# LayerNorm inverse standard deviation moved from ScalarE and VectorE to a GpSimd power operation

A Trainium2 kernel in raw Bass, reviewed for correctness before it was run.

## The reference

~~~python
import numpy as np
import jax
import jax.numpy as jnp
def _softmax(x, axis=-1):
    return jax.nn.softmax(x, axis=axis)
def _gelu(x):
    return jax.nn.gelu(x, approximate=True)
def _silu(x):
    return jax.nn.silu(x)
def _sigmoid(x):
    return jax.nn.sigmoid(x)
def _layernorm(x, axis=-1, eps=1e-05):
    m = jnp.mean(x, axis=axis, keepdims=True)
    v = jnp.var(x, axis=axis, keepdims=True)
    return (x - m) / jnp.sqrt(v + eps)
def _scatter_add(tgt, idx, src, axis=0):
    return tgt.at[idx].add(src)
def _segment_sum(src, seg, n):
    return jax.ops.segment_sum(src, seg, n)
kernel_name = 'mk_adj_resnorm_d1_adj_r2_853fbe'
def setup_inputs(seed: int=0):
    np.random.seed(seed)
    _w = jnp.asarray
    def _rec_inputs():
        import jax
        import jax.numpy as jnp
        _gk = jax.random.key(seed)
        x = -0.000929 + 1 * jax.random.normal(jax.random.fold_in(_gk, 1), (8192, 64), jnp.float32)
        _a = jax.random.bernoulli(jax.random.fold_in(_gk, 2), 0.00195312, (8192, 8192))
        _a = jnp.logical_or(_a, jnp.swapaxes(_a, -1, -2))
        _a = jnp.logical_or(_a, jnp.eye(8192, dtype=bool))
        _af = _a.astype(jnp.float32)
        _af = _af * jax.random.uniform(jax.random.fold_in(_gk, 3), (8192, 8192), jnp.float32, 0.05, 1)
        adj = _af
        return (x, adj)
    x, adj = _rec_inputs()
    def _L0_gnn_setup():
        import jax, jax.numpy as jnp
        import numpy as np
        P_DROP = 0.1
        key = jax.random.key(seed)
        k1, k2, k3 = jax.random.split(key, 3)
        N, D = (8192, 64)
        x = jax.random.normal(k1, (N, D), dtype=jnp.float32)
        adj = jax.random.uniform(k2, (N, N), dtype=jnp.float32)
        u = jax.random.uniform(k3, (N, D), dtype=jnp.float32)
        return {'x': x, 'adj': adj, 'u': u}
    _L0_gnn_all = _L0_gnn_setup()
    _L0_gnn_in = {k: v for k, v in _L0_gnn_all.items() if k in ('u',)}
    del _L0_gnn_all
    return {'x': x, 'adj': adj, 'L0_gnn_u': _L0_gnn_in['u']}
def reference(x, adj, L0_gnn_u):
    import jax
    import jax.numpy as jnp
    def _L0_gnn_ref(x, adj, u):
        import jax, jax.numpy as jnp
        import numpy as np
        P_DROP = 0.1
        keep = (u >= P_DROP).astype(x.dtype)
        x_drop = x * keep / (1.0 - P_DROP)
        return jnp.matmul(adj, x_drop)
    x = _layernorm(x + _L0_gnn_ref(x, adj, L0_gnn_u), axis=-1)
    return x
_drawn_inputs = setup_inputs
def setup_inputs(seed=0):
    import zlib
    import numpy as np
    out = dict(_drawn_inputs(seed))
    spreads = {}
    factors = {}
    for name, (base, spread) in spreads.items():
        noise = np.random.default_rng([zlib.crc32(name.encode()), seed]).standard_normal(out[name].shape)
        drawn = base * np.exp(spread * noise) if base else spread * noise
        out[name] = jnp.asarray(drawn.astype(out[name].dtype))
    for name, factor in factors.items():
        out[name] = (out[name] * factor).astype(out[name].dtype)
    return out
~~~

## The kernel before

This version passed the check below.

~~~python
from contextlib import ExitStack
import concourse.bass as bass
from concourse import mybir
P = 128
N = 8192
D = 64
CHUNKS = N // P
BANK = 512
HALVES = 2
BLOCK = HALVES * BANK
BLOCKS = N // BLOCK
CHUNKS_PER_BLOCK = BLOCK // P
CHUNKS_PER_HALF = CHUNKS_PER_BLOCK // HALVES
K_PER_PIECE = 2
K_PER_HALF_PIECE = 4
PIECE = K_PER_PIECE * BLOCK
PIECES = CHUNKS // K_PER_PIECE
LAST = BLOCKS * PIECES
SLOTS = 8
SPLITS = 4
GROUPS = PIECES // SLOTS
FINE_PIECES = 2
PARTS = 2
PART = PIECE // PARTS
DMA = 16
P_DROP = 0.1
EPS = 1e-5
def dropout_matmul_layernorm(nc, x, u, adj, out):
    fp32 = mybir.dt.float32
    fp32r = mybir.dt.float32r
    ALU = mybir.AluOpType
    ACT = mybir.ActivationFunctionType
    x_dram = x.rearrange("(p c) d -> p (c d)", p=P)
    u_dram = u.rearrange("(p c) d -> p (c d)", p=P)
    out_dram = out.rearrange("(p c) d -> p (c d)", p=P)
    with ExitStack() as ctx:
        def sbuf(name, shape, dt=fp32):
            return ctx.enter_context(nc.sbuf_tensor(name, shape, dt))
        def psum(name, shape):
            return ctx.enter_context(nc.psum_tensor(name, shape, fp32))
        def semaphore(name):
            return ctx.enter_context(nc.semaphore(name))
        x_sb = sbuf("x_sb", [P, CHUNKS, D])
        dropped = sbuf("dropped", [P, CHUNKS, D])
        weights = sbuf("weights", [P, CHUNKS, 2 * D], fp32r)
        raw = sbuf("raw", [P, SLOTS, PIECE])
        high = sbuf("high", [P, SPLITS, PIECE], fp32r)
        low = sbuf("low", [P, SPLITS, PIECE], fp32r)
        join = sbuf("join", [P, D])
        sums = sbuf("sums", [P, BLOCK])
        rows = sbuf("rows", [P, CHUNKS_PER_BLOCK, D])
        stats = sbuf("stats", [P, CHUNKS_PER_BLOCK, 6])
        mean = sbuf("mean", [P, CHUNKS_PER_BLOCK])
        apart = sbuf("apart", [P, CHUNKS_PER_BLOCK])
        squares = sbuf("squares", [P, CHUNKS_PER_BLOCK])
        between = sbuf("between", [P, CHUNKS_PER_BLOCK])
        var_eps = sbuf("var_eps", [P, CHUNKS_PER_BLOCK])
        std = sbuf("std", [P, CHUNKS_PER_BLOCK])
        rstd = sbuf("rstd", [P, CHUNKS_PER_BLOCK])
        centred = sbuf("centred", [P, CHUNKS_PER_BLOCK, D])
        normed = sbuf("normed", [P, CHUNKS_PER_BLOCK, D])
        acc = psum("acc", [P, BLOCK])
        turned = psum("turned", [P, CHUNKS_PER_BLOCK, D])
        x_loaded = semaphore("x_loaded")
        u_loaded = semaphore("u_loaded")
        raw_loaded = [semaphore(f"raw_loaded{s}") for s in range(SLOTS)]
        part_loaded = [semaphore(f"part_loaded{f}") for f in range(FINE_PIECES * PARTS)]
        drop_scaled = semaphore("drop_scaled")
        x_dropped = semaphore("x_dropped")
        weights_high = semaphore("weights_high")
        weights_ready = semaphore("weights_ready")
        join_zeroed = semaphore("join_zeroed")
        join_half = semaphore("join_half")
        join_ready = semaphore("join_ready")
        high_ready = semaphore("high_ready")
        low_ready = semaphore("low_ready")
        multiplied = semaphore("multiplied")
        sums_ready = semaphore("sums_ready")
        unit_turned = semaphore("unit_turned")
        rows_ready = semaphore("rows_ready")
        stats_ready = semaphore("stats_ready")
        parities_joined = semaphore("parities_joined")
        moments_ready = semaphore("moments_ready")
        var_ready = semaphore("var_ready")
        std_ready = semaphore("std_ready")
        rstd_ready = semaphore("rstd_ready")
        centred_ready = semaphore("centred_ready")
        normed_ready = semaphore("normed_ready")
        out_stored = semaphore("out_stored")
        last_normed = semaphore("last_normed")
        last_stored = semaphore("last_stored")
        block = ctx.enter_context(nc.Block())
        whole = slice(0, CHUNKS_PER_BLOCK)
        half = [slice(h * CHUNKS_PER_HALF, (h + 1) * CHUNKS_PER_HALF) for h in range(HALVES)]
        FIRST_FINE = LAST - FINE_PIECES
        parts = [(FIRST_FINE + f // PARTS, slice(f % PARTS * PART, (f % PARTS + 1) * PART))
                 for f in range(FINE_PIECES * PARTS)]
        def spread(values, c):
            return values[:, c].unsqueeze(2).broadcast_to([P, c.stop - c.start, D])
        @block.sync
        def _(sp):
            sp.dma_start(dropped[:, :, :], u_dram).then_inc(u_loaded, DMA)
            sp.dma_start(x_sb[:, :, :], x_dram).then_inc(x_loaded, DMA)
            for s in range(SLOTS):
                sp.dma_start(raw[:, s, :], adj[s]).then_inc(raw_loaded[s], DMA)
            def load(g, s):
                sp.wait_ge(low_ready, (g - 1) * SLOTS + s + 1)
                sp.dma_start(raw[:, s, :], adj[g * SLOTS + s]).then_inc(raw_loaded[s], DMA)
            with sp.Fori(1, BLOCKS * GROUPS - 1) as g:
                for s in range(SLOTS):
                    load(g, s)
            for s in range(SLOTS - FINE_PIECES):
                load(BLOCKS * GROUPS - 1, s)
            for f, (piece, part) in enumerate(parts):
                sp.wait_ge(low_ready, piece - SLOTS + 1)
                sp.dma_start(raw[:, piece % SLOTS, part], adj[piece][:, part]).then_inc(part_loaded[f], DMA)
            sp.wait_ge(last_normed, 1)
            start = (CHUNKS - CHUNKS_PER_HALF) * D
            sp.dma_start(out_dram[:, start:], normed[:, half[1], :]).then_inc(last_stored, DMA)
            sp.wait_ge(last_stored, DMA)
        @block.gpsimd
        def _(pool):
            nc.gpsimd.memset(join[:, :], 0.0).then_inc(join_zeroed, 1)
            pool.wait_ge(join_zeroed, 1)
            nc.gpsimd.affine_select(out=join[:, :], in_=join[:, :], compare_op=ALU.not_equal, fill=1.0,
                                    base=0, pattern=[[-1, D]], channel_multiplier=1).then_inc(join_half, 1)
            pool.wait_ge(join_half, 1)
            nc.gpsimd.affine_select(out=join[:, :], in_=join[:, :], compare_op=ALU.not_equal, fill=1.0,
                                    base=-D, pattern=[[-1, D]], channel_multiplier=1).then_inc(join_ready, 1)
            def finish(n, c, first=False):
                pool.wait_ge(moments_ready, n + 1)
                nc.gpsimd.tensor_tensor(centred[:, c, :], rows[:, c, :], spread(mean, c),
                                        ALU.subtract).then_inc(centred_ready, 1)
                pool.wait_ge(centred_ready, n + 1)
                pool.wait_ge(rstd_ready, n + 1)
                if not first:
                    pool.wait_ge(out_stored, n * DMA)
                nc.gpsimd.tensor_tensor(normed[:, c, :], centred[:, c, :], spread(rstd, c),
                                        ALU.mult).then_inc(normed_ready, 1)
                pool.wait_ge(normed_ready, n + 1)
                width = (c.stop - c.start) * D
                pool.dma_start(out_dram[:, bass.ds(n * CHUNKS_PER_BLOCK * D, width)],
                               normed[:, c, :]).then_inc(out_stored, DMA)
            finish(0, whole, True)
            with pool.Fori(1, BLOCKS - 1) as b:
                finish(b, whole)
            finish(BLOCKS - 1, half[0])
            pool.wait_ge(out_stored, BLOCKS * DMA)
        @block.scalar
        def _(act):
            act.wait_ge(x_dropped, 1)
            nc.scalar.copy(weights[:, :, 0:D], dropped[:, :, :]).then_inc(weights_high, 1)
            def split_high(g, s, buffer_used=True):
                act.wait_ge(raw_loaded[s], (g + 1) * DMA)
                if buffer_used:
                    act.wait_ge(multiplied, g * SLOTS + s - SPLITS + 1)
                nc.scalar.copy(high[:, s % SPLITS, :], raw[:, s, :]).then_inc(high_ready, 1)
            def split_high_parts():
                for f, (piece, part) in enumerate(parts):
                    act.wait_ge(part_loaded[f], DMA)
                    act.wait_ge(multiplied, piece - SPLITS + 1)
                    nc.scalar.copy(high[:, piece % SPLITS, part],
                                   raw[:, piece % SLOTS, part]).then_inc(high_ready, 1)
            def take_sums(done, columns):
                act.wait_ge(multiplied, done)
                nc.scalar.copy(sums[:, columns], acc[:, columns]).then_inc(sums_ready, 1)
            def deviation(n, c):
                act.wait_ge(var_ready, n + 1)
                nc.scalar.activation(std[:, c], var_eps[:, c], ACT.Sqrt).then_inc(std_ready, 1)
            for s in range(SLOTS):
                split_high(0, s, s >= SPLITS)
            with act.Fori(0, BLOCKS - 1) as b:
                with act.Fori(1, GROUPS) as g:
                    for s in range(SLOTS):
                        split_high(b * GROUPS + g, s)
                for s in range(SLOTS):
                    split_high((b + 1) * GROUPS, s)
                    if s == 1:
                        take_sums((b + 1) * PIECES, slice(0, BLOCK))
                deviation(b, whole)
            group = (BLOCKS - 1) * GROUPS
            with act.Fori(1, GROUPS // HALVES) as g:
                for s in range(SLOTS):
                    split_high(group + g, s)
            for s in range(SLOTS):
                split_high(group + GROUPS // HALVES, s)
                if s == 1:
                    take_sums(LAST - PIECES // HALVES, slice(0, BANK))
            deviation(BLOCKS - 1, half[0])
            for s in range(SLOTS - FINE_PIECES):
                split_high(group + GROUPS - 1, s)
            split_high_parts()
            take_sums(FIRST_FINE + len(parts), slice(BANK, BLOCK))
            deviation(BLOCKS, half[1])
        @block.vector
        def _(dve):
            dve.wait_ge(u_loaded, DMA)
            nc.vector.tensor_scalar(dropped[:, :, :], dropped[:, :, :], P_DROP, 1.0 / (1.0 - P_DROP),
                                    ALU.is_ge, ALU.mult).then_inc(drop_scaled, 1)
            dve.wait_ge(drop_scaled, 1)
            dve.wait_ge(x_loaded, DMA)
            nc.vector.tensor_tensor(dropped[:, :, :], dropped[:, :, :], x_sb[:, :, :],
                                    ALU.mult).then_inc(x_dropped, 1)
            dve.wait_ge(weights_high, 1)
            nc.vector.tensor_tensor(weights[:, :, D:2 * D], dropped[:, :, :],
                                    weights[:, :, 0:D].bitcast(fp32),
                                    ALU.subtract).then_inc(weights_ready, 1)
            def split_low(g, s):
                dve.wait_ge(high_ready, g * SLOTS + s + 1)
                nc.vector.tensor_tensor(low[:, s % SPLITS, :], raw[:, s, :],
                                        high[:, s % SPLITS, :].bitcast(fp32),
                                        ALU.subtract).then_inc(low_ready, 1)
            def split_low_parts():
                for f, (piece, part) in enumerate(parts):
                    dve.wait_ge(high_ready, FIRST_FINE + f + 1)
                    nc.vector.tensor_tensor(low[:, piece % SPLITS, part], raw[:, piece % SLOTS, part],
                                            high[:, piece % SPLITS, part].bitcast(fp32),
                                            ALU.subtract).then_inc(low_ready, 1)
            def statistics(n, c, residual, used=None):
                dve.wait_ge(unit_turned, n + 1)
                if used is not None:
                    dve.wait_ge(normed_ready, used)
                nc.vector.tensor_tensor(rows[:, c, :], turned[:, c, :], residual,
                                        ALU.add).then_inc(rows_ready, 1)
                dve.wait_ge(rows_ready, n + 1)
                for i in range(c.start, c.stop):
                    last = nc.vector.bn_stats(stats[:, i, :], rows[:, i, :])
                last.then_inc(stats_ready, 1)
                dve.wait_ge(stats_ready, n + 1)
                nc.vector.tensor_tensor(mean[:, c], stats[:, c, 1], stats[:, c, 4], ALU.add)
                nc.vector.tensor_tensor(apart[:, c], stats[:, c, 1], stats[:, c, 4], ALU.subtract)
                nc.vector.tensor_tensor(squares[:, c], stats[:, c, 2], stats[:, c, 5],
                                        ALU.add).then_inc(parities_joined, 1)
                dve.wait_ge(parities_joined, n + 1)
                nc.vector.scalar_tensor_tensor(between[:, c], apart[:, c], 0.25, apart[:, c],
                                               ALU.mult, ALU.mult)
                nc.vector.tensor_scalar(squares[:, c], squares[:, c], 1.0 / D, EPS, ALU.mult, ALU.add)
                nc.vector.tensor_scalar(mean[:, c], mean[:, c], 0.5, None,
                                        ALU.mult).then_inc(moments_ready, 1)
                dve.wait_ge(moments_ready, n + 1)
                nc.vector.tensor_tensor(var_eps[:, c], squares[:, c], between[:, c],
                                        ALU.add).then_inc(var_ready, 1)
            def reciprocal(n, c):
                dve.wait_ge(std_ready, n + 1)
                nc.vector.reciprocal(rstd[:, c], std[:, c]).then_inc(rstd_ready, 1)
            def middle_block(b, used):
                with dve.Fori(1, GROUPS) as g:
                    for s in range(SLOTS):
                        split_low(b * GROUPS + g, s)
                for s in range(SLOTS - 1):
                    split_low((b + 1) * GROUPS, s)
                    if s == SLOTS - 3:
                        residual = x_sb[:, bass.ds(b * CHUNKS_PER_BLOCK, CHUNKS_PER_BLOCK), :]
                        statistics(b, whole, residual, used)
                reciprocal(b, whole)
                split_low((b + 1) * GROUPS, SLOTS - 1)
            for s in range(SLOTS):
                split_low(0, s)
            middle_block(0, None)
            with dve.Fori(1, BLOCKS - 1) as b:
                middle_block(b, b)
            x_last = x_sb[:, CHUNKS - CHUNKS_PER_BLOCK:, :]
            group = (BLOCKS - 1) * GROUPS
            with dve.Fori(1, GROUPS // HALVES) as g:
                for s in range(SLOTS):
                    split_low(group + g, s)
            for s in range(SLOTS - 1):
                split_low(group + GROUPS // HALVES, s)
                if s == SLOTS - 3:
                    statistics(BLOCKS - 1, half[0], x_last[:, half[0], :], BLOCKS - 1)
            reciprocal(BLOCKS - 1, half[0])
            split_low(group + GROUPS // HALVES, SLOTS - 1)
            for s in range(SLOTS - FINE_PIECES):
                split_low(group + GROUPS - 1, s)
            split_low_parts()
            c = half[1]
            statistics(BLOCKS, c, x_last[:, c, :])
            nc.vector.tensor_tensor(centred[:, c, :], rows[:, c, :], spread(mean, c),
                                    ALU.subtract)
            reciprocal(BLOCKS, c)
            dve.wait_ge(rstd_ready, BLOCKS + 1)
            dve.wait_ge(out_stored, (BLOCKS - 1) * DMA)
            nc.vector.tensor_tensor(normed[:, c, :], centred[:, c, :], spread(rstd, c),
                                    ALU.mult).then_inc(last_normed, 1)
        @block.tensor
        def _(pe):
            def multiply_chunk(k, buffer, start, banks):
                for part in (high, low):
                    for n, bank in enumerate(banks):
                        last = nc.tensor.matmul(
                            acc[:, bank * BANK:(bank + 1) * BANK], weights[:, k, :],
                            part[:, buffer, start + n * BANK:start + (n + 1) * BANK],
                            start=(k == 0 and part is high), stop=(k == CHUNKS - 1 and part is low))
                return last
            def multiply(b, i):
                pe.wait_ge(low_ready, b * PIECES + i + 1)
                for j in range(K_PER_PIECE):
                    last = multiply_chunk(i * K_PER_PIECE + j, i % SPLITS, j * BLOCK, range(HALVES))
                last.then_inc(multiplied, 1)
            def multiply_half(h, i):
                piece = LAST - PIECES + h * PIECES // HALVES + i
                pe.wait_ge(low_ready, piece + 1)
                for j in range(K_PER_HALF_PIECE):
                    last = multiply_chunk(i * K_PER_HALF_PIECE + j, piece % SPLITS, j * BANK, (h,))
                last.then_inc(multiplied, 1)
            def multiply_parts():
                for f, (piece, part) in enumerate(parts):
                    pe.wait_ge(low_ready, FIRST_FINE + f + 1)
                    for start in range(part.start, part.stop, BANK):
                        k = CHUNKS - (LAST - piece) * K_PER_HALF_PIECE + start // BANK
                        last = multiply_chunk(k, piece % SPLITS, start, (HALVES - 1,))
                    last.then_inc(multiplied, 1)
            def turn(n, c):
                pe.wait_ge(sums_ready, n + 1)
                for i in range(c.start, c.stop):
                    last = nc.tensor.matmul(turned[:, i, :], sums[:, i * P:(i + 1) * P], join[:, :],
                                            start=True, stop=True)
                last.then_inc(unit_turned, 1)
            pe.wait_ge(weights_ready, 1)
            pe.wait_ge(join_ready, 1)
            with pe.Fori(0, BLOCKS - 1) as b:
                for i in range(PIECES):
                    multiply(b, i)
                turn(b, whole)
            for i in range(PIECES // HALVES):
                multiply_half(0, i)
            for i in range(2):
                multiply_half(1, i)
            turn(BLOCKS - 1, half[0])
            for i in range(2, PIECES // HALVES - FINE_PIECES):
                multiply_half(1, i)
            multiply_parts()
            turn(BLOCKS, half[1])
def kernel(x, adj, L0_gnn_u):
    import numpy as np
    import concourse.bacc as bacc
    from concourse.bass_utils import run_bass_kernel_spmd
    by_block = np.asarray(adj).reshape(P, BLOCKS, HALVES, CHUNKS_PER_HALF, P, CHUNKS)
    full = by_block[:, :-1].reshape(P, BLOCKS - 1, CHUNKS_PER_BLOCK, P, PIECES, K_PER_PIECE)
    full = full.transpose(1, 4, 3, 5, 2, 0).reshape(-1, P, PIECE)
    last = by_block[:, -1].reshape(P, HALVES, CHUNKS_PER_HALF, P, PIECES // HALVES, K_PER_HALF_PIECE)
    last = last.transpose(1, 4, 3, 5, 2, 0).reshape(-1, P, PIECE)
    arrays = {
        "x_dram": np.ascontiguousarray(x),
        "u_dram": np.ascontiguousarray(L0_gnn_u),
        "adj_dram": np.concatenate([full, last]),
    }
    nc = bacc.Bacc("TRN2", target_bir_lowering=False, num_devices=1)
    fp32 = mybir.dt.float32
    args = [nc.dram_tensor(name, a.shape, fp32, kind="ExternalInput").ap() for name, a in arrays.items()]
    out = nc.dram_tensor("out_dram", (N, D), fp32, kind="ExternalOutput").ap()
    dropout_matmul_layernorm(nc, *args, out)
    got = run_bass_kernel_spmd(nc, [arrays], core_ids=[0])
    return got.results[0]["out_dram"]
~~~

## The change

The change computes `rstd` as `var_eps ** -0.5` in one GpSimd `tensor_tensor` with `ALU.pow`, against a constant tile `minus_half`. This replaces a Sqrt on ScalarE followed by a reciprocal on VectorE. ScalarE is left with copies only, and VectorE no longer pauses its `split_low` stream to wait for the square root. GpSimd already does the centring and scaling of the early units, so it also produces `rstd` there. For the last half unit it produces `rstd` for VectorE's tail.

~~~diff
--- before.py
+++ after.py
@@ -28,9 +28,8 @@
 def dropout_matmul_layernorm(nc, x, u, adj, out):
     fp32 = mybir.dt.float32
     fp32r = mybir.dt.float32r
     ALU = mybir.AluOpType
-    ACT = mybir.ActivationFunctionType
     x_dram = x.rearrange("(p c) d -> p (c d)", p=P)
     u_dram = u.rearrange("(p c) d -> p (c d)", p=P)
     out_dram = out.rearrange("(p c) d -> p (c d)", p=P)
     with ExitStack() as ctx:
@@ -54,9 +53,9 @@
         apart = sbuf("apart", [P, CHUNKS_PER_BLOCK])
         squares = sbuf("squares", [P, CHUNKS_PER_BLOCK])
         between = sbuf("between", [P, CHUNKS_PER_BLOCK])
         var_eps = sbuf("var_eps", [P, CHUNKS_PER_BLOCK])
-        std = sbuf("std", [P, CHUNKS_PER_BLOCK])
+        minus_half = sbuf("minus_half", [P, CHUNKS_PER_BLOCK])
         rstd = sbuf("rstd", [P, CHUNKS_PER_BLOCK])
         centred = sbuf("centred", [P, CHUNKS_PER_BLOCK, D])
         normed = sbuf("normed", [P, CHUNKS_PER_BLOCK, D])
         acc = psum("acc", [P, BLOCK])
@@ -68,8 +67,9 @@
         drop_scaled = semaphore("drop_scaled")
         x_dropped = semaphore("x_dropped")
         weights_high = semaphore("weights_high")
         weights_ready = semaphore("weights_ready")
+        minus_half_ready = semaphore("minus_half_ready")
         join_zeroed = semaphore("join_zeroed")
         join_half = semaphore("join_half")
         join_ready = semaphore("join_ready")
         high_ready = semaphore("high_ready")
@@ -81,9 +81,8 @@
         stats_ready = semaphore("stats_ready")
         parities_joined = semaphore("parities_joined")
         moments_ready = semaphore("moments_ready")
         var_ready = semaphore("var_ready")
-        std_ready = semaphore("std_ready")
         rstd_ready = semaphore("rstd_ready")
         centred_ready = semaphore("centred_ready")
         normed_ready = semaphore("normed_ready")
         out_stored = semaphore("out_stored")
@@ -119,19 +118,26 @@
             sp.dma_start(out_dram[:, start:], normed[:, half[1], :]).then_inc(last_stored, DMA)
             sp.wait_ge(last_stored, DMA)
         @block.gpsimd
         def _(pool):
+            nc.gpsimd.memset(minus_half[:, :], -0.5).then_inc(minus_half_ready, 1)
             nc.gpsimd.memset(join[:, :], 0.0).then_inc(join_zeroed, 1)
             pool.wait_ge(join_zeroed, 1)
             nc.gpsimd.affine_select(out=join[:, :], in_=join[:, :], compare_op=ALU.not_equal, fill=1.0,
                                     base=0, pattern=[[-1, D]], channel_multiplier=1).then_inc(join_half, 1)
             pool.wait_ge(join_half, 1)
             nc.gpsimd.affine_select(out=join[:, :], in_=join[:, :], compare_op=ALU.not_equal, fill=1.0,
                                     base=-D, pattern=[[-1, D]], channel_multiplier=1).then_inc(join_ready, 1)
+            pool.wait_ge(minus_half_ready, 1)
+            def scale(n, c):
+                pool.wait_ge(var_ready, n + 1)
+                nc.gpsimd.tensor_tensor(rstd[:, c], var_eps[:, c], minus_half[:, c],
+                                        ALU.pow).then_inc(rstd_ready, 1)
             def finish(n, c, first=False):
                 pool.wait_ge(moments_ready, n + 1)
                 nc.gpsimd.tensor_tensor(centred[:, c, :], rows[:, c, :], spread(mean, c),
                                         ALU.subtract).then_inc(centred_ready, 1)
+                scale(n, c)
                 pool.wait_ge(centred_ready, n + 1)
                 pool.wait_ge(rstd_ready, n + 1)
                 if not first:
                     pool.wait_ge(out_stored, n * DMA)
@@ -144,8 +150,9 @@
             finish(0, whole, True)
             with pool.Fori(1, BLOCKS - 1) as b:
                 finish(b, whole)
             finish(BLOCKS - 1, half[0])
+            scale(BLOCKS, half[1])
             pool.wait_ge(out_stored, BLOCKS * DMA)
         @block.scalar
         def _(act):
             act.wait_ge(x_dropped, 1)
@@ -163,11 +170,8 @@
                                    raw[:, piece % SLOTS, part]).then_inc(high_ready, 1)
             def take_sums(done, columns):
                 act.wait_ge(multiplied, done)
                 nc.scalar.copy(sums[:, columns], acc[:, columns]).then_inc(sums_ready, 1)
-            def deviation(n, c):
-                act.wait_ge(var_ready, n + 1)
-                nc.scalar.activation(std[:, c], var_eps[:, c], ACT.Sqrt).then_inc(std_ready, 1)
             for s in range(SLOTS):
                 split_high(0, s, s >= SPLITS)
             with act.Fori(0, BLOCKS - 1) as b:
                 with act.Fori(1, GROUPS) as g:
@@ -176,23 +180,20 @@
                 for s in range(SLOTS):
                     split_high((b + 1) * GROUPS, s)
                     if s == 1:
                         take_sums((b + 1) * PIECES, slice(0, BLOCK))
-                deviation(b, whole)
             group = (BLOCKS - 1) * GROUPS
             with act.Fori(1, GROUPS // HALVES) as g:
                 for s in range(SLOTS):
                     split_high(group + g, s)
             for s in range(SLOTS):
                 split_high(group + GROUPS // HALVES, s)
                 if s == 1:
                     take_sums(LAST - PIECES // HALVES, slice(0, BANK))
-            deviation(BLOCKS - 1, half[0])
             for s in range(SLOTS - FINE_PIECES):
                 split_high(group + GROUPS - 1, s)
             split_high_parts()
             take_sums(FIRST_FINE + len(parts), slice(BANK, BLOCK))
-            deviation(BLOCKS, half[1])
         @block.vector
         def _(dve):
             dve.wait_ge(u_loaded, DMA)
             nc.vector.tensor_scalar(dropped[:, :, :], dropped[:, :, :], P_DROP, 1.0 / (1.0 - P_DROP),
@@ -239,22 +240,17 @@
                                         ALU.mult).then_inc(moments_ready, 1)
                 dve.wait_ge(moments_ready, n + 1)
                 nc.vector.tensor_tensor(var_eps[:, c], squares[:, c], between[:, c],
                                         ALU.add).then_inc(var_ready, 1)
-            def reciprocal(n, c):
-                dve.wait_ge(std_ready, n + 1)
-                nc.vector.reciprocal(rstd[:, c], std[:, c]).then_inc(rstd_ready, 1)
             def middle_block(b, used):
                 with dve.Fori(1, GROUPS) as g:
                     for s in range(SLOTS):
                         split_low(b * GROUPS + g, s)
-                for s in range(SLOTS - 1):
+                for s in range(SLOTS):
                     split_low((b + 1) * GROUPS, s)
                     if s == SLOTS - 3:
                         residual = x_sb[:, bass.ds(b * CHUNKS_PER_BLOCK, CHUNKS_PER_BLOCK), :]
                         statistics(b, whole, residual, used)
-                reciprocal(b, whole)
-                split_low((b + 1) * GROUPS, SLOTS - 1)
             for s in range(SLOTS):
                 split_low(0, s)
             middle_block(0, None)
             with dve.Fori(1, BLOCKS - 1) as b:
@@ -263,22 +259,19 @@
             group = (BLOCKS - 1) * GROUPS
             with dve.Fori(1, GROUPS // HALVES) as g:
                 for s in range(SLOTS):
                     split_low(group + g, s)
-            for s in range(SLOTS - 1):
+            for s in range(SLOTS):
                 split_low(group + GROUPS // HALVES, s)
                 if s == SLOTS - 3:
                     statistics(BLOCKS - 1, half[0], x_last[:, half[0], :], BLOCKS - 1)
-            reciprocal(BLOCKS - 1, half[0])
-            split_low(group + GROUPS // HALVES, SLOTS - 1)
             for s in range(SLOTS - FINE_PIECES):
                 split_low(group + GROUPS - 1, s)
             split_low_parts()
             c = half[1]
             statistics(BLOCKS, c, x_last[:, c, :])
             nc.vector.tensor_tensor(centred[:, c, :], rows[:, c, :], spread(mean, c),
                                     ALU.subtract)
-            reciprocal(BLOCKS, c)
             dve.wait_ge(rstd_ready, BLOCKS + 1)
             dve.wait_ge(out_stored, (BLOCKS - 1) * DMA)
             nc.vector.tensor_tensor(normed[:, c, :], centred[:, c, :], spread(rstd, c),
                                     ALU.mult).then_inc(last_normed, 1)
~~~

## The check

The check is the build for the chip, then a run in the instruction-level simulator with its race detector on. The run must end, and the outputs must be finite and agree with the reference within bounds. The ways it can end:

A. it passes
B. a data race: two accesses to the same memory (SBUF, PSUM or DRAM) that nothing orders, a PSUM bank conflict among them
C. a semaphore race: a wait that different increments can meet, or an increment or clear that is not ordered with a wait and can change what the wait sees
D. deadlock or hang: instructions wait on each other for ever, whether the build finds the cycle, the simulator stops, or the run times out
E. NaN or inf turns up in an output or on the way
F. wrong values: finite, but they differ from the reference by more than the check allows
G. a read of memory that was never written or still holds another tile's data, or an access out of bounds
H. the build refuses the kernel: no space, an operand or instruction that the hardware rules do not allow, or a check of the builder such as low-precision accumulation
I. the chip stops the program with an error

## The review, before the run

**Counts.** `var_ready` gets one VectorE increment per `statistics` call, for n = 0 to 8, nine in all. `scale` waits for n + 1, and it runs in `finish` for n = 0 to 7 and once as `scale(BLOCKS, half[1])`. `rstd_ready` therefore reaches 9, now from GpSimd alone, and VectorE's `dve.wait_ge(rstd_ready, BLOCKS + 1)` can be met. `std`, `std_ready`, `deviation` and `reciprocal` are gone everywhere. Both rewritten `split_low` loops still issue eight splits per group, so `low_ready` is unchanged.

**Deadlock.** `statistics(b)` waits `normed_ready >= b`. That needs only `finish(b-1)`, whose inputs come from `statistics(b-1)`. `statistics(BLOCKS)` does not wait on GpSimd, so `scale(BLOCKS, half[1])` finds its ninth `var_ready`. No cycle was found.

**`var_eps` reuse.** GpSimd is the new reader. Before rewriting the tile, VectorE waits `normed_ready >= b`. GpSimd passed `pool.wait_ge(rstd_ready, n + 1)` before that `normed`, so the old read has finished. Units 7 and 8 use disjoint columns 0:4 and 4:8. The same chain protects `between` and `squares` now that `std_ready` is gone.

**`rstd` reuse.** `scale(n)` overwrites what `normed(n-1)` read, and GpSimd has already waited `normed_ready >= n`. VectorE's tail reads columns 4:8 after `rstd_ready >= 9`.

**`minus_half`.** One memset covers all eight columns, and `pool.wait_ge(minus_half_ready, 1)` comes before any read.

**`normed[:, half[1], :]`.** VectorE waits `out_stored >= 112`, which is seven stores. The eighth store is issued only after GpSimd has itself seen 112, so its partial increments cannot fill the count.

**`centred[:, half[1], :]` in the VectorE tail: the least trusted place.** The subtract into `centred[:, c, :]` carries no `then_inc`. The later `nc.vector.tensor_tensor(normed[:, c, :], centred[:, c, :], ...)` reads it on the same engine.

Before the change, `reciprocal(BLOCKS, c)` stood between them and VectorE incremented `rstd_ready` itself. Waiting for 9 proved that the reciprocal had completed, and the earlier subtract with it.

Now the ninth increment comes from GpSimd's `scale(BLOCKS, half[1])`, which depends only on the ninth `var_ready`. VectorE posts that with the `var_eps` add, the instruction just before the subtract. GpSimd can finish the power and release the wait without the subtract having completed. The other wait, on `out_stored`, concerns old stores. No event seen by the `normed` multiply covers the subtract.

The Trainium skill's "VectorE: DVE Perf Modes" page says the drain does not make a same-engine read after write safe without a semaphore. The kernel follows that rule elsewhere: `rows_ready`, `stats_ready`, `parities_joined` and `moments_ready` are all VectorE waits on VectorE's own results. A detector that models completion should report the subtract and the multiply as unordered over 4 × 64 columns. In practice the power probably takes long enough that the values come out right, so the race report is the likely symptom.

**GpSimd's own path.** `finish` keeps `centred_ready`, `rstd_ready` and `normed_ready` waits on its own results, so its reads after writes are ordered.

**Numerics and build.** `var_eps` is a variance plus 1e-5, so it is positive and the power is finite. All operands are fp32 in SBUF with matching `[128, c]` shapes, and GpSimd touches no PSUM. Some doubt remains whether the builder accepts `ALU.pow` in a GpSimd `tensor_tensor`. Matmul flags, PSUM banks and DMA layouts are untouched.

Chances: A 0.13, B 0.75, C 0.01, D 0.01, E 0.01, F 0.02, G 0.01, H 0.05, I 0.01.

Forecast: B

## The result

The version failed with a data race.

~~~text
RaceCondition: Single-core race (core 0)
READ(centred) without proper synchronization with prior op WRITE(centred) which is DVE instruction #398, but this READ is only synchronized with DVE instructions through #397.
Prior Instruction I-782 : DVE TensorTensor out=[dt.float32@centred_set+256:[[512, 128], [1, 256]]] in=[dt.float32@rows_set+256:[[512, 128], [1, 256]], dt.float32@mean_set+4:[[8, 128], [1, 4], [0, 64]]] op=AluOpType.subtract 
Current Instruction I-785 : DVE TensorTensor wait:S[out_stored]>=112 out=[dt.float32@normed_set+256:[[512, 128], [1, 256]]] in=[dt.float32@centred_set+256:[[512, 128], [1, 256]], dt.float32@rstd_set+4:[[8, 128], [1, 4], [0, 64]]] op=AluOpType.mult  update:S[last_normed]++1
~~~

## The repair

A later version passed the same check. Against the failing version:

~~~diff
--- before.py
+++ after.py
@@ -86,6 +86,7 @@
         centred_ready = semaphore("centred_ready")
         normed_ready = semaphore("normed_ready")
         out_stored = semaphore("out_stored")
+        last_centred = semaphore("last_centred")
         last_normed = semaphore("last_normed")
         last_stored = semaphore("last_stored")
         block = ctx.enter_context(nc.Block())
@@ -270,7 +271,8 @@
             c = half[1]
             statistics(BLOCKS, c, x_last[:, c, :])
             nc.vector.tensor_tensor(centred[:, c, :], rows[:, c, :], spread(mean, c),
-                                    ALU.subtract)
+                                    ALU.subtract).then_inc(last_centred, 1)
+            dve.wait_ge(last_centred, 1)
             dve.wait_ge(rstd_ready, BLOCKS + 1)
             dve.wait_ge(out_stored, (BLOCKS - 1) * DMA)
             nc.vector.tensor_tensor(normed[:, c, :], centred[:, c, :], spread(rstd, c),
~~~

## Which parts matter

Each of these was run through the same check:

- only the part of the repair at lines 89 to 89 (from `last_normed = semaphore("last_normed")`) of the failing version: failed with a data race, as before

## Why

The fault is in VectorE's tail. The subtract `nc.vector.tensor_tensor(centred[:, c, :], rows[:, c, :], spread(mean, c), ALU.subtract)` carries no `then_inc`. The multiply that follows reads the same `centred[:, c, :]`, and nothing it waits on covers the subtract's completion.

Before the change the gap was closed indirectly. `reciprocal(BLOCKS, c)` ran on VectorE after the subtract and incremented `rstd_ready`. VectorE then waited `rstd_ready >= BLOCKS + 1`, which is 9, on its own later instruction. Once that instruction was known to be complete, the subtract before it on the same engine was complete too.

The change removed the reciprocal and left the wait line untouched. All nine `rstd_ready` increments now come from GpSimd, the ninth from `scale(BLOCKS, half[1])`. That call waits only for the ninth `var_ready`, which VectorE posts on the `var_eps` add. In code order the add comes directly before the subtract.

The events run as follows:

1. VectorE completes the `var_eps` add, and `var_ready` reaches 9.
2. GpSimd computes `rstd[:, half[1]]`, and `rstd_ready` reaches 9.
3. VectorE passes its wait knowing that the add is complete, and nothing more about its own stream.
4. The multiply reads `centred`, whose writer is one instruction past that point.

The message says the same. The write is DVE instruction #398, and the read is synchronized "only ... through #397", one instruction short. That fits the `var_eps` add as the last one covered. Both accesses start at `centred_set+256`, which is 4 × 64, and cover 256 elements per partition: the columns of `half[1]`. The wait `S[out_stored]>=112` is 7 × 16. It concerns stores by GpSimd and says nothing of the subtract.

The repair has three lines. Two act together: `.then_inc(last_centred, 1)` on the subtract, and `dve.wait_ge(last_centred, 1)` before the multiply. The multiply can then start only after the subtract has signalled completion. This is a cure, because the order is carried by an event of the producing instruction. The semaphore is new, has one increment and one wait, and is used once outside any loop, so no other increment can meet the wait.

The third line declares `last_centred`. The run with only that declaration failed with a data race as before, so it is needed only because the other two name it. The increment without the wait was not run. The repair touches no line of the power computation, `minus_half` or `scale`.

The version with the repair passes with `ALU.pow` on GpSimd still in place. The builder therefore accepts the instruction, and the results agree with the reference within bounds.

The evidence does not show whether the failing version would have produced wrong numbers, since the result shown is the race report, with no output values. Placing the `centred` subtract before the `var_eps` add, so that the `var_ready` chain covers it, might also close the gap; not run.

## On a chip

It could do harm: the Trainium skill's "VectorE: DVE Perf Modes" page reports measured stale reads between two consecutive VectorE instructions without a semaphore, and says the drain is no protection. Here the multiply also waits for GpSimd's power, which may give the subtract time to land, but the code does not guarantee it. Nothing shown measures this sequence on a chip.

## The review in hindsight

The review was right in both cause and letter. The step that decided it was asking who now posts the awaited value: "Now the ninth increment comes from GpSimd's `scale(BLOCKS, half[1])`, which depends only on the ninth `var_ready`." From there it placed the `var_eps` add just before the subtract, which fits the tool's #397 against #398. It also gave the extent correctly as 4 × 64 columns.

It dismissed the other wait with a reason: `out_stored` concerns old stores. Its remaining doubt, whether the builder accepts `ALU.pow` on GpSimd, is closed by the repaired version, which keeps that operation and passes. No real flaw shows.

## What to carry to other kernels

When a computation moves from one engine to another, list every wait on its semaphore and ask what each wait used to prove besides the value it names. A wait on an engine's own later compute instruction, as on VectorE here, may also have covered that engine's earlier compute instructions (though not DMAs it started), and that cover can be lost when another engine takes over the increment, even if the counts still match. An instruction without `then_inc` whose result is read later on the same engine deserves a fresh look after such a move. The Trainium skill's "VectorE: DVE Perf Modes" page says that program order on VectorE does not make such a read safe.
